# A change to a kernel

A Trainium2 kernel in Tile for eight cores. Each change is traced through the code before it is run; then its result is given, and at the end why.

## The inputs

From the reference program:

~~~python
kernel_name = 'mk_macaron_d1_jaxref_r4_c71fda'
_drawn_inputs = setup_float32
def setup_float32(seed: int=0):
    np.random.seed(seed)
    _w = jnp.asarray
    def _L0_attn_setup():
        import jax, jax.numpy as jnp
        import numpy as np
        D_MODEL = 256
        key = jax.random.key(0)
        kx, kq, kk, kv, ko = jax.random.split(key, 5)
        s = 1.0 / np.sqrt(D_MODEL)
        return {'x': jax.random.normal(kx, (4, 1024, D_MODEL), dtype=jnp.float32), 'W_q': jax.random.normal(kq, (D_MODEL, D_MODEL), dtype=jnp.float32) * s, 'W_k': jax.random.normal(kk, (D_MODEL, D_MODEL), dtype=jnp.float32) * s, 'W_v': jax.random.normal(kv, (D_MODEL, D_MODEL), dtype=jnp.float32) * s, 'W_o': jax.random.normal(ko, (D_MODEL, D_MODEL), dtype=jnp.float32) * s}
    _L0_attn_in = _L0_attn_setup()
    def _L0_ffn_setup():
        import jax, jax.numpy as jnp
        import numpy as np
        B, S, H, FF, E = (4, 1024, 256, 1024, 8)
        EPS = 1e-05
        key = jax.random.key(0)
        ks = jax.random.split(key, 8)
        std = 0.02
        return {'x': jax.random.normal(ks[0], (B, S, H), jnp.float32), 'norm_weight': jnp.ones((H,), jnp.float32), 'router_w': jax.random.normal(ks[1], (E, H), jnp.float32) * std, 'router_b': jnp.zeros((E,), jnp.float32), 'fc1_w': jax.random.normal(ks[2], (E, FF, H), jnp.float32) * std, 'fc1_b': jnp.zeros((E, FF), jnp.float32), 'fc2_w': jax.random.normal(ks[3], (E, H, FF), jnp.float32) * std, 'fc2_b': jnp.zeros((E, H), jnp.float32)}
    _L0_ffn_in = _L0_ffn_setup()
    _d = {'L0_attn_x': _L0_attn_in['x'], 'L0_attn_W_q': _L0_attn_in['W_q'], 'L0_attn_W_k': _L0_attn_in['W_k'], 'L0_attn_W_v': _L0_attn_in['W_v'], 'L0_attn_W_o': _L0_attn_in['W_o'], 'L0_ffn_norm_weight': _L0_ffn_in['norm_weight'], 'L0_ffn_router_w': _L0_ffn_in['router_w'], 'L0_ffn_router_b': _L0_ffn_in['router_b'], 'L0_ffn_fc1_w': _L0_ffn_in['fc1_w'], 'L0_ffn_fc1_b': _L0_ffn_in['fc1_b'], 'L0_ffn_fc2_w': _L0_ffn_in['fc2_w'], 'L0_ffn_fc2_b': _L0_ffn_in['fc2_b']}
    _x0 = _d['L0_attn_x']
    _d['L0_attn_x'] = jax.random.normal(jax.random.fold_in(jax.random.key(0), 1), (32, 512, 256), dtype=_x0.dtype)
    del _x0
    return _d
def setup_float32(seed=0):
    import zlib
    import numpy as np
    out = dict(_drawn_inputs(seed))
    spreads = {'L0_ffn_norm_weight': (1.0, 0.2),
     'L0_ffn_router_b': (0.0, 0.525),
     'L0_ffn_fc1_b': (0.0, 0.276),
     'L0_ffn_fc2_b': (0.0, 0.1)}
    factors = {}
    for name, (base, spread) in spreads.items():
        noise = np.random.default_rng([zlib.crc32(name.encode()), seed]).standard_normal(out[name].shape)
        drawn = base * np.exp(spread * noise) if base else spread * noise
        out[name] = jnp.asarray(drawn.astype(out[name].dtype))
    for name, factor in factors.items():
        out[name] = (out[name] * factor).astype(out[name].dtype)
    return out
def setup_inputs():
    return {k: jnp.asarray(v).astype(jnp.bfloat16) for k, v in setup_float32(0).items()}
~~~

## The kernel

This version passes the check below. Parts that the changes do not touch are left out, as marked.

~~~python
import numpy as np
import ml_dtypes
import concourse.bass as bass
import concourse.tile as tile
from concourse import mybir
from concourse.libnrt import ArmIdentity, PhysicalAddress
from concourse.kernels.custom_comms.operand import get_peer_info
F32 = mybir.dt.float32
BF = mybir.dt.bfloat16
F16 = mybir.dt.float16
I32 = mybir.dt.int32
I16 = mybir.dt.int16
U32 = mybir.dt.uint32
ACT = mybir.ActivationFunctionType
OP = mybir.AluOpType
AX = mybir.AxisListType
P = 128
NT = 16
H = 256
FF = 1024
NE = 8
HW = H + 4 * NE
NTOK = 16384
K_SEL = 2048
RG = [list(range(8))]
GROUPS = [dict(j0=0, nj=12, C=256, M=128, nt=2, nhi=8), dict(j0=12, nj=4, C=96, M=96, nt=1, nhi=3)]
BND = [-64.0, -12.0, -5.0, -3.4, -2.6, -2.0, -1.4, -0.7, 0.0]
COARSE = 3
REFINE = 6
BIG = 16384.0
TSET = "natural_log_exp_and_others"
def input_shard_spec():
    c = ("core_a", "core_b", "hbm")
    return {"L0_attn_x": (c, None, None), "L0_ffn_fc1_w": (c, None, None), "L0_ffn_fc2_w": (c, None, None)}
def _consts():
# ... lines 36 to 55 left out
    rowt = np.tile(row[None], (P, 1))
    tid = np.zeros((P, NT))
    reset = np.ones((P, NE, NT))
    cap = np.zeros((P, NT))
    for g in GROUPS:
        for jl in range(g["nj"]):
            tid[:, g["j0"] + jl] = jl * P + p + 1
            cap[:, g["j0"] + jl] = g["C"] // 32
        reset[:, :, g["j0"]] = 0.0
    diag = (p[:, None, None] // 32 == np.arange(4)[None, :, None]) * np.ones((1, 1, 24))
    parts = [rowt[:, 0:7], rowt[:, 7:14], rowt[:, 14:21], rowt[:, 21:28], rowt[:, 28:36], tid,
# ... lines 67 to 71 left out
def nosync(tc, frm, to, why):
    tc.add_manual_dep(frm.ins, to.ins.name, mybir.DependencyInfo(mybir.DependencyClass.NoSync, mybir.DependencyReason.DATA), reason=why)
def kernel(tc, ins, outs):
# ... lines 75 to 78 left out
    with ExitStack() as st:
        def pool(name, bufs=1, space=None):
            kw = {} if space is None else dict(space=space)
            return st.enter_context(tc.tile_pool(name=name, bufs=bufs, **kw))
        PS = bass.MemoryType.PSUM
# ... lines 84 to 94 left out
        k.psm = pool("psm", 1, PS)
        _body(tc, nc, ins, outs, k)
def _body(tc, nc, ins, outs, k):
    v, s, g, t, sy = nc.vector, nc.scalar, nc.gpsimd, nc.tensor, nc.sync
    k.pid_sp, k.pid_act = sy.partition_id(), s.partition_id()
    cb_np, shift_np, iota_np, cf_np, offs = _consts()
    s.preload_act_table_set(TSET)
    cb = k.con.tile([P, 3 * P + 14], BF, name="cb")
    k.krow = cb[0:2, 3 * P:]
    s.dma_start(out=cb[:], in_=nc.inline_tensor(cb_np, name="kcb")[:, :])
    xt = k.res.tile([P, NT, H], BF, name="xt", tag="xa")
    xr = ins["L0_attn_x"][:, :, :].rearrange("b s h -> (b s) h").rearrange("(j p) h -> p j h", p=P)
    for q in range(4):
        sy.dma_start(out=xt[:, 4 * q:4 * q + 4, :], in_=xr[:, 4 * q:4 * q + 4, :])
    rwb = k.rt.tile([NE, H], BF, name="rwb")
    s.dma_start(out=rwb[:], in_=ins["L0_ffn_router_w"][:, :])
    nwb = k.rt.tile([NE, H], BF, name="nwb")
    s.dma_start(out=nwb[:], in_=ins["L0_ffn_norm_weight"][:].unsqueeze(0).to_broadcast([NE, H]))
    rbb = k.rt.tile([P, NE], BF, name="rbb")
    s.dma_start(out=rbb[:], in_=ins["L0_ffn_router_b"][:].unsqueeze(0).to_broadcast([P, NE]))
    rows = k.rt.tile([66, P], BF, name="rows")
    sy.dma_start(out=rows[64:66, :], in_=ins["L0_ffn_norm_weight"][:].rearrange("(k p) -> k p", p=P))
    sy.dma_start(out=rows[0:64, :], in_=ins["L0_ffn_fc1_b"][:, :].rearrange("e (f p) -> (e f) p", p=P))
    raw1 = k.wk.tile([P, 8, H], BF, name="raw1", tag="hT0")
    sy.dma_start(out=raw1[:], in_=ins["L0_ffn_fc1_w"][0, :, :].rearrange("(f p) h -> p f h", p=P))
    cf = k.con.tile([P, cf_np.shape[1]], F32, name="cf")
    s.dma_start(out=cf[:], in_=nc.inline_tensor(cf_np, name="kcf")[:, :])
    raw2 = k.wk.tile([P, 2, FF], BF, name="raw2", tag="hT0")
    sy.dma_start(out=raw2[:], in_=ins["L0_ffn_fc2_w"][0, :, :].rearrange("(q p) f -> p q f", p=P))
    shift = k.con.tile([P, 4, P], F16, name="shift")
    sy.dma_start(out=shift[:].rearrange("p a b -> p (a b)"), in_=nc.inline_tensor(shift_np, name="kshift")[:, :])
    iota = k.con.tile([P, 40 * NT + 512], F16, name="iota")
    sy.dma_start(out=iota[:], in_=nc.inline_tensor(iota_np, name="kiota")[:, :].to_broadcast([P, 40 * NT + 512]))
    k.b2 = k.con.tile([P, NE, H], BF, name="b2")
    k.load_b2 = lambda: sy.dma_start(out=k.b2[:], in_=ins["L0_ffn_fc2_b"][:, :].rearrange("(o e) h -> o e h", o=1).to_broadcast([P, NE, H]))
    W = {}
    for n in "qkvo":
        W[n] = k.wk.tile([P, 2, H], BF, name=f"W{n}", tag="uT", bufs=4)
        sy.dma_start(out=W[n][:], in_=ins[f"L0_attn_W_{n}"][:, :].rearrange("(a p) d -> p a d", p=P))
    k.warm_rhs = cb[:, 0:3 * P]
    k.ident, k.ustr, k.cmask = cb[:, 0:P], cb[:, P:2 * P], cb[:, 2 * P:3 * P]
# ... lines 136 to 138 left out
    k.ident_f = k.con.tile([P, P], F32, name="ident_f")
    v.tensor_copy(out=k.ident_f[:], in_=k.ident)
    k.ones = k.con.tile([P, P], BF, name="ones")
    v.memset(k.ones[:], 1.0)
    k.ones_f = k.con.tile([P, P], F32, name="ones_f")
    v.memset(k.ones_f[:], 1.0)
    k.epsr = k.con.tile([P, 1], F32, name="epsr")
    v.memset(k.epsr[:], 1e-10)
    k.nhalf = k.con.tile([P, P], BF, name="nhalf")
    v.memset(k.nhalf[:], -0.5)
    rwf = k.rt.tile([NE, H], F32, name="rwf")
    rsum = k.rt.tile([NE, 1], F32, name="rsum")
# ... lines 151 to 153 left out
    k.rw2 = k.con.tile([P, 2, 2, NE], BF, name="rw2")
    prw = k.psm.tile([P, 2, NE], F32, name="prw", tag="pm2")
    for kk in range(2):
        t.transpose(prw[:, kk, :], rwf[:, kk * P:(kk + 1) * P], k.ident_f[0:NE, 0:NE])
    v.tensor_copy(out=k.rw2[:, :, 0, :], in_=prw[:])
    v.tensor_tensor(out=k.rw2[:, :, 1, :], in0=prw[:], in1=k.rw2[:, :, 0, :], op=OP.subtract)
    k.rb = rbb
    k.acc = [k.dram.tile([12 * P, H], BF, name=f"acc{l}") for l in range(2)]
    k.xnD = [k.dram.tile([NT * P, HW], I16, name=f"xn{l}") for l in range(2)]
    k.ovD = [k.dram.tile([NT * P, H], BF, name=f"ov{l}") for l in range(2)]
    k.lgp = k.psm.tile([P, NT, NE], F32, name="lgp0", tag="pm")[:]
    mv, bsall = stat_tiles(k, "r0", NT)
    wmine = [k.wk.tile([P, FF], BF, name=f"wmine{q}", tag="zT", bufs=4) for q in range(4)]
    def prep(q):
        pt = k.pst.tile([P, FF], BF, name="ptw", tag="pt")
        if q < 2:
            for f in range(8):
                t.transpose(pt[:, f * P:(f + 1) * P], raw1[:, f, q * P:(q + 1) * P], k.ident)
            s.activation(out=wmine[q][:], in_=pt[:], func=ACT.Copy, scale=k.b1[:, 64 + q:65 + q])
        else:
            for f in range(4):
                for c in range(2):
                    t.transpose(pt[:, f * H + c * P:f * H + (c + 1) * P], raw2[:, c, ((q - 2) * 4 + f) * P:((q - 2) * 4 + f + 1) * P], k.ident)
            s.copy(out=wmine[q][:], in_=pt[:])
    for b in range(2):
        route_pre(nc, k, xt, b, bsall)
    prow = k.pst.tile([P, 66], BF, name="prow", tag="pt")
    t.transpose(prow[:], rows[:], k.ident[0:66, 0:66])
    k.b1 = k.con.tile([P, 66], F32, name="b1")
# ... lines 183 to 187 left out
    k.wall = k.wts.tile([P, NE, 4, FF], BF, name="wall")
    def attn_weights():
        k.M = k.wts.tile([P, 2, H], BF, name="Mqk")
        k.N = k.wts.tile([P, 2, H + 3 * NE], BF, name="Nvo")
        for dm in range(2):
            ps = k.psh.tile([P, H], F32, name="psM", tag="ph")
# ... lines 194 to 196 left out
        pt = k.pst.tile([P, 2, 2, P], BF, name="ptwo", tag="pt")
# ... lines 198 to 200 left out
        woT = k.raw.tile([P, 2, H + NE], BF, name="woT")
        s.copy(out=woT[:, :, 0:H], in_=pt[:].rearrange("p m a c -> p m (a c)"))
        for m in range(2):
            ps = k.psh.tile([P, NE], F32, name="psr", tag="ph")
# ... lines 205 to 210 left out
        for dm in range(2):
            ps = k.psh.tile([P, H + NE], F32, name="psN", tag="ph")
# ... lines 213 to 218 left out
    x1 = k.res.tile([P, NT, H], BF, name="x1", tag="xb")
    ar = k.acc[0][:, :].rearrange("(j p) h -> p j h", p=P)
    st = {}
    def first_half(e):
        if e == 0:
            for b in range(3):
                sy.dma_start(out=x1[:, 4 * b:4 * b + 4, :], in_=ar[:, 4 * b:4 * b + 4, :])
            st["t"] = stat_tiles(k, "a0", 12)
        elif e < 5:
            for j in range(3 * e - 3, 3 * e):
                nc.vector.bn_stats(out=st["t"][1][:, j, :], in_=x1[:, j, :])
        elif e == 5:
            st[0] = att_stats(nc, k, x1, 0, 12, *st["t"])
    ffn_b(tc, nc, k, r1, 0, xt, x1, first_half)
    x2 = k.res.tile([P, NT, H], BF, name="x2", tag="xa")
    lraw = k.rt.tile([P, NT, NE], F32, name="lraw")
# ... lines 235 to 238 left out
    st[3] = att_stats(nc, k, x1, 12, 4)
# ... lines 240 to 253 left out
    sy.dma_start(out=k.acc[1][:, :].rearrange("(j p) h -> p j h", p=P), in_=x2[:, 0:12, :])
    r2 = route(tc, nc, k, x2, mv2, 1)
    ffn_a(tc, nc, k, r2, 1, x2)
    x3 = k.res.tile([P, 4, H], BF, name="x3")
    ffn_b(tc, nc, k, r2, 1, x2, x3)
    send_out(tc, nc, k, x2, x3, outs)
def send_out(tc, nc, k, x2, x3, outs):
    s, sy = nc.scalar, nc.sync
    NP = 3
    flat = lambda a: a.rearrange("p j h -> p (j h)")
    xb = k.res.tile([P, NT, H], BF, name="evx", tag="xb")
    lands = [flat(x2[:, 4 * i:4 * i + 4, :]) for i in range(3)] + [flat(xb[:, 4 * i:4 * i + 4, :]) for i in range(4)]
    for tag, n in (("zT", 4), ("uT", 4), ("gv", 4), ("z", 2)):
        lands += [k.wk.tile([P, 4 * H], BF, name=f"ev{tag}{i}", tag=tag, bufs=n)[:] for i in range(n)]
    evA = [None] + [lands[NP * r:NP * r + NP] for r in range(7)]
    hts = [k.wk.tile([P, 8, H], BF, name=f"evh{i}", tag="hT0") for i in range(2)]
    evB = [None] + [k.dram.tile([P, 4 * H], BF, name=f"evB{r}")[:, :] for r in range(1, 4)]
    evB += [flat(hts[i // 2][:, 4 * (i % 2):4 * (i % 2) + 4, :]) for i in range(4)]
    of = outs[0][:, :, :].rearrange("(r b) s h -> r (b s) h", r=8)
    def bits(core):
        pa = PhysicalAddress.from_phys(core)
        return bin(get_peer_info(pa, root(core)).peer_dma_mask).count("1")
    def root(core):
        arm = arms[core]
        return next(q.pa for q in arms.values() if q.logical == arm.logical - arm.logical % 8)
# ... lines 279 to 300 left out
    sy.dma_start(out=of[0, 0:12 * P, :], in_=k.acc[1][:, :], cond=(k.pid_sp == 0))
    for r, b in [(1, b) for b in range(NP)] + [(r, b) for b in range(NP) for r in others]:
        sy.dma_start(out=rows(r, b), in_=evA[r][b], cond=(k.pid_sp == 0))
    for r in range(8):
        sy.dma_start(out=of[r, 12 * P:, :].rearrange("(j p) h -> p j h", p=P),
                     in_=x3[:] if r == 0 else evB[r].rearrange("p (j h) -> p j h", h=H), cond=(k.pid_sp == 0))
def stat_tiles(k, name, n):
    mv = k.rt.tile([P, 2, n], F32, name=f"mv{name}", tag=f"mv{n}", bufs=2)
    bs = k.rt.tile([P, n, 6], F32, name=f"bs{name}", tag=f"bs{n}", bufs=2)
    return mv, bs
def finish_stats(nc, k, mv, bs, n, scale, bias, newton=False):
    v = nc.vector
    tmp = k.wk.tile([P, 3, n], F32, name="stmp", tag=f"stmp{n}")
# ... lines 314 to 317 left out
    if newton:
        va = k.wk.tile([P, n], F32, name="va", tag=f"va{n}")
        v.tensor_scalar(out=va[:], in0=tmp[:, 1, :], scalar1=bias, scalar2=None, op0=OP.add)
        yi = k.wk.tile([P, n], I32, name="yi", tag=f"yi{n}")
        v.tensor_scalar(out=yi[:], in0=va[:].bitcast(I32), scalar1=1, scalar2=None, op0=OP.logical_shift_right)
        y = k.wk.tile([P, n], F32, name="yn", tag=f"yn{n}")[:]
        v.tensor_scalar(out=y.bitcast(I32), in0=yi[:], scalar1=-1.0, scalar2=float(0x5f3759df), op0=OP.mult, op1=OP.add)
        for it in range(3):
            q = k.wk.tile([P, n], F32, name="qn", tag=f"qn{n}")
            v.tensor_tensor(out=q[:], in0=y, in1=y, op=OP.mult)
            q2 = k.wk.tile([P, n], F32, name="q2n", tag=f"q2n{n}")
            v.scalar_tensor_tensor(out=q2[:], in0=q[:], scalar=-0.5, in1=va[:], op0=OP.mult, op1=OP.mult)
            y2 = mv[:, 1, :] if it == 2 else k.wk.tile([P, n], F32, name="yn", tag=f"yn{n}")[:]
# ... lines 331 to 337 left out
def route_pre(nc, k, x, b, bsall):
# ... lines 339 to 341 left out
    pt = k.pst.tile([P, 4, 2, P], BF, name="pt", tag="pt")
    for jj in range(4):
        for kk in range(2):
            t.transpose(pt[:, jj, kk, :], x[:, 4 * b + jj, kk * P:(kk + 1) * P], k.ident)
    xT = k.wk.tile([P, 4, 2, P], BF, name="xT", tag="z")
    s.copy(out=xT[:], in_=pt[:])
    for jj in range(4):
        n = 0
        for kk in range(2):
            for hl in range(2):
                t.matmul(k.lgp[:, 4 * b + jj, :], lhsT=xT[:, jj, kk, :], rhs=k.rw2[:, kk, hl, :], start=(n == 0), stop=(n == 3))
                n += 1
def route(tc, nc, k, x, mv, l, share=None):
    v, s, g, t, sy = nc.vector, nc.scalar, nc.gpsimd, nc.tensor, nc.sync
    lg = k.rt.tile([P, NE, NT], F32, name="lg")
    lgv = lg[:].rearrange("p e j -> p j e")
    v.tensor_tensor(out=lgv, in0=k.lgp, in1=mv[:, 1, :].unsqueeze(2).to_broadcast([P, NT, NE]), op=OP.mult)
    v.tensor_tensor(out=lgv, in0=lgv, in1=k.rb[:].unsqueeze(1).to_broadcast([P, NT, NE]), op=OP.add)
    mx = k.rt.tile([P, NT], F32, name="mx")
    v.tensor_reduce(out=mx[:], in_=lgv, axis=AX.X, op=OP.max)
    v.tensor_tensor(out=lgv, in0=lgv, in1=mx[:].unsqueeze(2).to_broadcast([P, NT, NE]), op=OP.subtract)
    ex = k.rt.tile([P, NE, NT], F32, name="ex")
    s.activation(out=ex[:], in_=lg[:], func=ACT.Exp)
    sm = k.rt.tile([P, NT], F32, name="sm")
    v.tensor_reduce(out=sm[:], in_=ex[:].rearrange("p e j -> p j e"), axis=AX.X, op=OP.add)
    lns = k.rt.tile([P, NT], F32, name="lns")
    s.activation(out=lns[:], in_=sm[:], func=ACT.Ln)
    lp = k.rt.tile([P, NE, NT], F32, name="lp")
    v.tensor_tensor(out=lp[:], in0=lg[:], in1=lns[:].unsqueeze(1).to_broadcast([P, NE, NT]), op=OP.subtract)
    ptl = k.psm.tile([P, P], F32, name="ptl", tag="pm2")
    t.transpose(ptl[:], lp[:].rearrange("p e j -> p (e j)"), k.ident_f[:])
    lpT = k.rt.tile([P, P], F32, name="lpT")
    lpc = v.tensor_copy(out=lpT[:], in_=ptl[:])
    xn = k.res.tile([P, NT, HW], I16, name="xn", tag="xb")
    pr = k.rt.tile([P, NE, NT], F32, name="pr")
# ... lines 377 to 379 left out
    for j in range(NT):
        on_v = j % 5 != 4 and j % 3 != 1 if share else j % 16 in (0, 2, 4, 7, 9, 12, 14)
        xi = (v if on_v else g).tensor_scalar(out=xn[:, j, 0:H].bitcast(BF), in0=x[:, j, :], scalar1=mv[:, 0, j:j + 1], scalar2=mv[:, 1, j:j + 1], op0=OP.subtract, op1=OP.mult)
        if on_v and not share:
            nosync(tc, xi, lpc, "the exchange first")
    def write_xn(after):
        for gi, gr in enumerate(GROUPS):
            d = sy.dma_start(out=k.xnD[l][gr["j0"] * P:(gr["j0"] + gr["nj"]) * P, :].rearrange("(j p) h -> p j h", p=P), in_=xn[:, gr["j0"]:gr["j0"] + gr["nj"], :])
            tc.add_manual_dep(d.ins, after.ins.name, mybir.DependencyInfo(mybir.DependencyClass.Sync, mybir.DependencyReason.DATA), reason="the exchange first")
    vals = k.rt.tile([P, P], F32, name="vals")
    thrs = k.rt.tile([1, NE], F32, name="thrs")
    thrf = k.rt.tile([1, NE], F32, name="thrf")
    so = [vals[:], thrs[:], thrf[:]] + ([share[0][:]] if share else [])
    cm = tc.collective(replica_groups=RG, shared_outs=so, sems=5)
    cc = cm.__enter__()
    ra, rc, rf, rw1, rw2 = cc.sems
    inc = {rw1: 0, rw2: 0}
    def send_weights(pieces):
        for q, h in pieces if share else ():
            sem = (rw1, rw2)[q // 2]
            hs = slice(h * FF // 2, (h + 1) * FF // 2)
            inc[sem] += cc.remote_dma_broadcast_einops(share[0][:, :, q, hs], share[1][q][:, hs], remote_sem=sem, repeat="R p f -> S p R f")
# ... lines 402 to 410 left out
    steps = search(tc, nc, k, vals, write_xn, warm)
    thr, last = next(steps)
    ic = cc.remote_dma_broadcast_einops(thrs[:], thr[:], remote_sem=rc, repeat="R p c -> S p (R c)")
    send_weights([(2, 0), (2, 1), (3, 0)])
    cc.wait_inc(rc, ic, acquire=[thrs[:]])
    next(steps)
    pth = k.psm.tile([P, NE], F32, name="pth", tag="pm")
    pth_mm = t.matmul(pth[:], lhsT=k.ones_f[0:1, :], rhs=thrs[:], start=True, stop=True)
    warm.then(pth_mm)
    thb = k.rt.tile([P, 1, NE], F32, name="thb")
    def close():
        fin, end = r["fin"]
        i = cc.remote_dma_broadcast_einops(thrf[:], fin[:], remote_sem=rf, repeat="R p c -> S p (R c)")
        send_weights([(3, 1)])
        if share:
            cc.wait_inc(rw1, inc[rw1], acquire=[share[0][:, :, 0:2, :]])
            cc.wait_inc(rw2, inc[rw2], acquire=[share[0][:, :, 2:4, :]])
        cc.wait_inc(rf, i, acquire=[thrf[:]])
        cm.__exit__(None, None, None)
        pf = k.psh.tile([P, NE], F32, name="pthf", tag="ph")
        r["thf"] = t.matmul(pf[:], lhsT=k.ones_f[0:1, :], rhs=thrf[:], start=True, stop=True)
        s.copy(out=thb[:, 0, :], in_=pf[:])
    sel = k.rt.tile([P, NE, NT], BF, name="sel")
    v.tensor_tensor(out=sel[:], in0=lp[:], in1=pth[:].unsqueeze(2).to_broadcast([P, NE, NT]), op=OP.is_ge)
    sel2 = sel[:].rearrange("p e j -> p (e j)")
    csm = k.rt.tile([P, NE * NT], F32, name="csm")
    v.tensor_tensor_scan(out=csm[:], data0=k.reset, data1=sel2, initial=0.0, op0=OP.mult, op1=OP.add)
    cse = k.rt.tile([P, NE * NT], BF, name="cse")
    v.tensor_tensor(out=cse[:], in0=csm[:], in1=sel2, op=OP.subtract)
    prk = k.psm.tile([P, NE * NT], F32, name="prk", tag="pm2")
    warm.then(t.matmul(prk[:], lhsT=k.ustr, rhs=sel2, start=True, stop=False))
    lastp = t.matmul(prk[:], lhsT=k.ones[:], rhs=cse[:], start=False, stop=True)
    tv = k.rt.tile([P, NE, NT], F16, name="tv")
    v.tensor_tensor(out=tv[:], in0=sel[:], in1=k.tid.unsqueeze(1).to_broadcast([P, NE, NT]), op=OP.mult)
    rki = k.rt.tile([P, NE * NT], I32, name="rki")
    v.tensor_copy(out=rki[:], in_=prk[:])
    loi = k.rt.tile([P, NE * NT], I32, name="loi")
    v.tensor_scalar(out=loi[:], in0=rki[:], scalar1=31, scalar2=None, op0=OP.bitwise_and)
    lof = k.rt.tile([P, NE, NT], F16, name="lof")
    v.tensor_copy(out=lof[:].rearrange("p e j -> p (e j)"), in_=loi[:])
    hii = k.rt.tile([P, NE * NT], I32, name="hii")
    v.tensor_scalar(out=hii[:], in0=rki[:], scalar1=5, scalar2=None, op0=OP.logical_shift_right)
    hif = k.rt.tile([P, NE, NT], F16, name="hif")
    v.tensor_copy(out=hif[:].rearrange("p e j -> p (e j)"), in_=hii[:])
    r = dict(idxg=k.rt.tile([P, NE, 3], U32, name="idxg"), idxs=k.rt.tile([P, NE, 2], U32, name="idxs"),
             thb=thb, tid1=k.rt.tile([P, NE, 1], F32, name="tid1"))
    NJA = GROUPS[0]["nj"]
    ov = k.rt.tile([P, NE, NT], BF, name="ov")
    r["ov"] = ov
    def spill():
        oa = k.wk.tile([P, NE, NT], BF, name="oa", tag="oa", bufs=1)
        a = v.tensor_tensor(out=oa[:], in0=hif[:], in1=k.cap.unsqueeze(1).to_broadcast([P, NE, NT]), op=OP.is_ge)
        nosync(tc, a, r["rt"], "lists first")
        oc = k.wk.tile([P, 1], BF, name="oc", tag="oc", bufs=1)
        with nc.allow_low_precision(reason="counts up to 128 are exact in bf16"):
            r["ovi"] = v.scalar_tensor_tensor(out=ov[:], in0=oa[:], scalar=1.0, in1=sel[:], op0=OP.mult, op1=OP.mult, accum_out=oc[:])
        pf = k.psh.tile([1, 1], F32, name="pf", tag="ph")
        t.matmul(pf[:], lhsT=oc[:], rhs=k.ones[:, 0:1], start=True, stop=True)
        fl = k.rt.tile([1, 1], I32, name="fl")
        s.copy(out=fl[:], in_=pf[:])
        r["flag"] = nc.values_load(fl[0:1, 0:1], min_val=0, max_val=NTOK)
    r["spill"] = spill
    def onehots(e0, ec):
        es = slice(e0, e0 + ec)
        ohl = k.wk.tile([P, ec, 32, NT], F16, name="ohl", tag=f"ohl{ec}", bufs=1 if ec == 4 else 2)
        o = v.tensor_tensor(out=ohl[:], in0=k.iota32.rearrange("p (c j) -> p c j", j=NT).unsqueeze(1).to_broadcast([P, ec, 32, NT]),
                        in1=lof[:, es, :].unsqueeze(2).to_broadcast([P, ec, 32, NT]), op=OP.is_equal)
        if "rt" in r:
            nosync(tc, o, r["ovi"], "first chunk first")
        ohh = k.wk.tile([P, ec, 8, NT], F16, name="ohh", tag=f"ohh{ec}", bufs=1 if ec == 4 else 2)
        v.tensor_tensor(out=ohh[:], in0=k.iota8.rearrange("p (c j) -> p c j", j=NT).unsqueeze(1).to_broadcast([P, ec, 8, NT]),
                        in1=hif[:, es, :].unsqueeze(2).to_broadcast([P, ec, 8, NT]), op=OP.is_equal)
        return ohl, ohh
    def slots(e0, ec, ohl, ohh, behind=None):
        es = slice(e0, e0 + ec)
        rt = k.wk.tile([P, ec, 8, NT], F16, name="rt", tag=f"rt{ec}", bufs=1)
        r.setdefault("rt", v.tensor_tensor(out=rt[:], in0=ohh[:], in1=tv[:, es, :].unsqueeze(2).to_broadcast([P, ec, 8, NT]), op=OP.mult))
        M = 32 * ec
        lv = ohl[:].rearrange("p e c j -> p (e c) j")
        pl = k.psm.tile([M, ec, 12], F32, name="pl", tag="pm")
        for j in range(NJA):
            m = t.matmul(pl[:, :, 0:8], lhsT=lv[:, :, j], rhs=rt[:, :, :, j], start=(j == 0), stop=(j == NJA - 1))
            if j == 0 and behind is not None:
                nosync(tc, m, behind, "thresholds first")
        for j in range(NJA, NT):
            t.matmul(pl[:, :, 8:12], lhsT=lv[:, :, j], rhs=rt[:, :, 0:4, j], start=(j == NJA), stop=(j == NT - 1))
        ls = k.wk.tile([M, ec, 3, 4], F16, name="ls", tag=f"ls{ec}")
        dg = k.diag[0:M, :].rearrange("p (e c) -> p e c", c=24)[:, 0:ec, 0:12]
        v.tensor_tensor(out=ls[:].rearrange("p e q r -> p e (q r)"), in0=pl[:], in1=dg, op=OP.mult)
        pi = k.psm.tile([P, ec, 3], F32, name="pi", tag="pm2")
        for rr in range(4):
            r["lm"] = t.matmul(pi[:], lhsT=k.shift[0:M, rr, :], rhs=ls[:, :, :, rr], start=(rr == 0), stop=(rr == 3))
        ii = v.tensor_scalar(out=r["idxg"][:, es, 0:2], in0=pi[:, :, 0:2], scalar1=-1.0, scalar2=0.0, op0=OP.add, op1=OP.max)
        r.setdefault("first", ii)
        v.tensor_scalar(out=r["idxg"][:, es, 2:3], in0=pi[:, :, 2:3], scalar1=12.0 * P - 1, scalar2=12.0 * P, op0=OP.add, op1=OP.max)
        z0 = k.wk.tile([P, ec, 2], F32, name="z0", tag=f"z0{ec}")
        v.tensor_scalar(out=z0[:], in0=pi[:, :, 0:2], scalar1=0.5, scalar2=BIG, op0=OP.is_lt, op1=OP.mult)
        z1 = k.wk.tile([P, ec, 2], F32, name="z1", tag=f"z1{ec}")
        v.scalar_tensor_tensor(out=z1[:], in0=pi[:, :, 0:2], scalar=-1.0, in1=z0[:], op0=OP.add, op1=OP.add)
        v.tensor_copy(out=r["idxs"][:, es, :], in_=z1[:])
        v.tensor_copy(out=r["tid1"][:, es, :], in_=pi[:, :, 2:3])
    oh0 = onehots(0, 2)
    next(steps)
    slots(0, 2, *oh0)
    r["fin"] = next(steps)
    nosync(tc, s.preload_act_table_set("gelu_and_others"), r["fin"][1][1], "after the search")
    def weights():
        w = k.wk.tile([P, NE, NT], F32, name="w", tag="w", bufs=1)
        v.tensor_tensor(out=w[:], in0=lp[:], in1=thb[:, 0, :].unsqueeze(2).to_broadcast([P, NE, NT]), op=OP.is_ge)
        v.tensor_tensor(out=w[:], in0=w[:], in1=pr[:], op=OP.mult)
        gs = k.wk.tile([P, NT], F32, name="gs", tag="gs", bufs=1)
        v.tensor_reduce(out=gs[:], in_=w[:].rearrange("p e j -> p j e"), axis=AX.X, op=OP.add)
        v.tensor_scalar(out=gs[:], in0=gs[:], scalar1=1e-9, scalar2=2.0, op0=OP.max, op1=OP.mult)
        v.reciprocal(out=gs[:], in_=gs[:])
        wt = k.wk.tile([P, NE, NT], F16, name="w16", tag="w16", bufs=1)
        v.tensor_tensor(out=wt[:], in0=w[:], in1=gs[:].unsqueeze(1).to_broadcast([P, NE, NT]), op=OP.mult)
        return wt
    def more(e0, ec):
        slots(e0, ec, *onehots(e0, ec), r["fin"][1][0] if e0 == 2 else r["thf"])
    r["more"] = more
    r["close"] = close
    r["warm"] = warm
    r["weights"] = weights
    return r
class Warm:
    def __init__(self, tc, nc, k):
        self.tc, self.nc, self.k, self.last = tc, nc, k, None
    def __call__(self, after, n):
        k = self.k
        ps = k.psy.tile([P, 3 * P], F32, name="pwarm", tag="py")
        for i in range(n):
            m = self.nc.tensor.matmul(ps[:], lhsT=k.ident, rhs=k.warm_rhs, start=True, stop=True)
            nosync(self.tc, m, after, "keep the clock up")
            after = m
        self.last = after
    def then(self, inst):
        if self.last is not None:
            nosync(self.tc, inst, self.last, "after the warm-up")
        self.last = None
def search(tc, nc, k, vals, after_first, warm):
    v, s, t, g = nc.vector, nc.scalar, nc.tensor, nc.gpsimd
    last = [None, None]
    def count(T, early=True, on_v=4):
        cntd = k.wk.tile([P, 4], BF, name="cntd", tag="cntd")
        cnta = k.wk.tile([P, 7], BF, name="cnta", tag="cnta")
        pc = (k.psm if early else k.psh).tile([P, 7], F32, name="pc", tag="pm" if early else "ph")
        warm.then(t.matmul(pc[:], lhsT=k.ones[0:2, :], rhs=k.krow[:, 4 - on_v:11 - on_v], start=True, stop=False))
        with nc.allow_low_precision(reason="counts up to 128 are exact in bf16"):
            for i in range(on_v, 7):
                scr = k.wk.tile([P, P], BF, name="scra", tag="scra")
                last[1] = s.activation(out=scr[:], in_=vals[:], func=ACT.Sign, scale=-1.0, bias=T[:, i:i + 1], accum_out=cnta[:, i:i + 1])
            for i in range(on_v):
                scr = k.wk.tile([P, P], BF, name="scr", tag="scr")
                v.tensor_scalar(out=scr[:], in0=vals[:], scalar1=T[:, i:i + 1], scalar2=None, op0=OP.is_ge, op1=OP.add, accum_out=cntd[:, i:i + 1])
        if on_v:
            t.matmul(pc[:, 0:on_v], lhsT=k.ones[:], rhs=cntd[:, 0:on_v], start=False, stop=False)
        last[0] = t.matmul(pc[:, on_v:7], lhsT=k.nhalf[:], rhs=cnta[:, on_v:7], start=False, stop=True)
        return pc
    pc = count(k.T0)
    j1 = k.wk.tile([P, 7], F32, name="j1", tag="j1")
    lw = k.wk.tile([P, 2], F32, name="lw", tag="lw")
    jj = v.scalar_tensor_tensor(out=j1[:], in0=pc[:], scalar=0.0, in1=k.db, op0=OP.is_ge, op1=OP.mult, accum_out=lw[:, 0:1])
    after_first(jj)
    j2 = k.wk.tile([P, 7], F32, name="j2", tag="j1")
    v.scalar_tensor_tensor(out=j2[:], in0=pc[:], scalar=0.0, in1=k.dw, op0=OP.is_ge, op1=OP.mult, accum_out=lw[:, 1:2])
    lo = k.wk.tile([P, 1], F32, name="lo", tag="lo")
    v.tensor_scalar(out=lo[:], in0=lw[:, 0:1], scalar1=BND[0], scalar2=None, op0=OP.add)
    st = k.wk.tile([P, 8], F32, name="st", tag="st")
    v.scalar_tensor_tensor(out=st[:], in0=lw[:, 1:2].to_broadcast([P, 8]), scalar=BND[1] - BND[0], in1=k.pw, op0=OP.add, op1=OP.mult)
    T = k.wk.tile([P, 7], F32, name="T", tag="T")
    v.tensor_scalar(out=T[:], in0=k.j7, scalar1=st[:, 0:1], scalar2=lo[:, 0:1], op0=OP.mult, op1=OP.add)
    for n in range(REFINE):
        base = k.wk.tile([P, 7], F32, name="base", tag="base")
        if n + 1 < REFINE:
            v.tensor_scalar(out=base[:], in0=k.j7, scalar1=st[:, n + 1:n + 2], scalar2=lo[:, 0:1], op0=OP.mult, op1=OP.add)
        pc = count(T, n < COARSE, 4 if n <= COARSE else 0)
        s7 = k.wk.tile([P, 8], F32, name="s7", tag="s7")
        lo_in = lo
        v.tensor_scalar(out=s7[:, 0:7], in0=pc[:], scalar1=0.0, scalar2=None, op0=OP.is_ge, op1=OP.add, accum_out=s7[:, 7:8])
        if n + 1 < REFINE:
            T = k.wk.tile([P, 7], F32, name="T", tag="T")
            v.scalar_tensor_tensor(out=T[:], in0=st[:, n:n + 1].to_broadcast([P, 7]), scalar=s7[:, 7:8], in1=base[:], op0=OP.mult, op1=OP.add)
            lo2 = k.wk.tile([P, 1], F32, name="lo2", tag="lo")
            v.tensor_scalar(out=lo2[:], in0=st[:, n:n + 1], scalar1=s7[:, 7:8], scalar2=lo[:, 0:1], op0=OP.mult, op1=OP.add)
            lo = lo2
        if n + 1 >= COARSE:
            thr = None
            if n + 1 in (COARSE, REFINE):
                thr = k.rt.tile([1, 1], F32, name=f"thr{n}")
                v.scalar_tensor_tensor(out=thr[:], in0=st[0:1, n:n + 1], scalar=s7[0:1, 7:8], in1=lo_in[0:1, :], op0=OP.mult, op1=OP.add)
            yield thr, last
def mlp_in(tc, nc, k, gr, gi, e, xgs, r):
    v, s, g, t = nc.vector, nc.scalar, nc.gpsimd, nc.tensor
    M, nt, C = gr["M"], gr["nt"], gr["C"]
    xeT = k.wk3.tile([P, 2, C], BF, name="xeT", tag=f"xeT{gi}")
    for i in range(nt):
        pt = k.pst.tile([P, 2, M], BF, name="ptx", tag="pt")
        for kk in range(2):
            tr = t.transpose(pt[:, kk, :], xgs[0:M, i, kk * P:(kk + 1) * P].bitcast(BF), k.ident[0:M, 0:M])
            r["warm"].then(tr)
        (s.copy if gi == 0 and e < 2 else v.tensor_copy)(out=xeT[:, :, i * M:(i + 1) * M], in_=pt[:])
    hT = k.wk.tile([P, 8, C], BF, name="hT", tag=f"hT{gi}")
    G = 512 // C // 2 * 2
    for f0 in range(0, 8, G):
        ph = k.psh.tile([P, G, C], F32, name="ph", tag="ph")
        for f in range(f0, f0 + G):
            for kk in range(2):
                t.matmul(ph[:, f - f0, :], lhsT=k.wall[:, e, kk, f * P:(f + 1) * P], rhs=xeT[:, kk, :], start=(kk == 0), stop=(kk == 1))
        for f in range(f0, f0 + G):
            k.gelus.append(s.activation(out=hT[:, f, :], in_=ph[:, f - f0, :], func=ACT.Gelu, bias=k.b1[:, e * 8 + f:e * 8 + f + 1]))
    return hT
def mlp_out(tc, nc, k, gr, gi, e, hT, wt, out_tiles):
    v, t = nc.vector, nc.tensor
    M, nt = gr["M"], gr["nt"]
    w = lambda i: wt[0:M, i:i + 1]
    f2 = k.wall[:, e, 2:4, :].rearrange("p a (f h) -> p (a f) h", h=H)
    for i in range(nt):
        b2w = k.wk3.tile([P, H], BF, name="b2w", tag="b2w")
        v.tensor_scalar(out=b2w[0:M, :], in0=k.b2[0:M, e, :], scalar1=w(i), scalar2=None, op0=OP.mult)
        py = k.psy.tile([M, H], F32, name="py", tag="py")
        for f in range(8):
            k.last_fc2 = t.matmul(py[:], lhsT=hT[:, f, i * M:(i + 1) * M], rhs=f2[:, f, :], start=(f == 0), stop=(f == 7))
        v.scalar_tensor_tensor(out=out_tiles[i][0:M, :], in0=py[:], scalar=w(i), in1=b2w[0:M, :], op0=OP.mult, op1=OP.add)
def gather(nc, k, src, idx, M, xg):
    return nc.gpsimd.indirect_dma_start(out=xg[0:M, :], out_offset=None, in_=src, in_offset=bass.IndirectOffsetOnAxis(ap=idx, axis=0))
def slot_weights(nc, k, r, xg, M, n, pe, name):
    v = nc.vector
    lp, pr = xg[0:M, :, H:H + 2 * NE].bitcast(F32), xg[0:M, :, H + 2 * NE:].bitcast(F32)
    ge = k.wk3.tile([P, n, NE], F32, name="ge", tag=f"ge{n}", bufs=2)
    v.tensor_tensor(out=ge[0:M], in0=lp, in1=r["thb"][0:M].to_broadcast([M, n, NE]), op=OP.is_ge)
    v.tensor_tensor(out=ge[0:M], in0=ge[0:M], in1=pr, op=OP.mult)
    gs = k.wk3.tile([P, n], F32, name="gs", tag=f"gs{n}", bufs=2)
# ... lines 643 to 645 left out
    wt = k.wk3.tile([P, n], F32, name=name, tag=f"wt{n}", bufs=3)
# ... lines 647 to 649 left out
def ffn_a(tc, nc, k, r, l, x):
    g = nc.gpsimd
    gr = GROUPS[0]
    M, nt = gr["M"], gr["nt"]
    k.gelus = []
    def get(e):
        xg = k.wk3.tile([P, nt, HW], I16, name="xg", tag="xgA", bufs=3)
        for i in range(nt):
            k.last_get = gather(nc, k, k.xnD[l][:, :], r["idxg"][0:M, e, i:i + 1], M, xg[:, i, :])
        return xg
    xgs = [get(0), get(1)]
    r["spill"]()
    r["close"]()
    overflow(tc, nc, k, r, l, x)
    r["more"](2, 2)
    r["warm"](r["lm"], 2)
    h = mlp_in(tc, nc, k, gr, 0, 0, xgs[0], r)
    if l == 0:
        tc.add_manual_dep(k.load_b2().ins, r["first"].ins.name, mybir.DependencyInfo(mybir.DependencyClass.Sync, mybir.DependencyReason.DATA), reason="lists first")
        base = nc.sync.dma_start(out=k.acc[l][:, :].rearrange("(j p) h -> p j h", p=P), in_=x[:, 0:12, :])
        tc.add_manual_dep(base.ins, k.gelus[0].ins.name, mybir.DependencyInfo(mybir.DependencyClass.Sync, mybir.DependencyReason.DATA), reason="weights first")
    prev = []
    for e in range(NE):
        wt = slot_weights(nc, k, r, xgs[e], M, nt, lambda p: [p[:, :, e]], "wtA")
        hn = mlp_in(tc, nc, k, gr, 0, e + 1, xgs[e + 1], r) if e + 1 < NE else None
        if e == 0:
            r["more"](4, 4)
        if e + 2 < NE:
            xgs.append(get(e + 2))
        ys = [k.wk3.tile([P, H], BF, name="ys", tag="ys", bufs=6) for _ in range(nt)]
        mlp_out(tc, nc, k, gr, 0, e, h, wt, ys)
        h = hn
        sc = []
        for i in range(nt):
            sc.append(g.indirect_dma_start(out=k.acc[l][:, :], out_offset=bass.IndirectOffsetOnAxis(ap=r["idxs"][0:M, e, i:i + 1], axis=0),
                                           in_=ys[i][0:M, :], in_offset=None, bounds_check=gr["nj"] * P - 1, oob_is_err=False, compute_op=OP.add))
        for a in sc:
            for b in prev:
                tc.add_manual_dep(a.ins, b.ins.name, mybir.DependencyInfo(mybir.DependencyClass.Sync, mybir.DependencyReason.DATA), reason="experts add in turn")
        prev = sc
        if nt > 1:
            tc.declare_no_dep(sc[1].ins, sc[0].ins, reason="two slot tiles of one expert hold different tokens")
def overflow(tc, nc, k, r, l, x):
    v, s, g, t, sy = nc.vector, nc.scalar, nc.gpsimd, nc.tensor, nc.sync
    with tc.If(r["flag"] > 0, preferred_fallthrough_block=False):
        wo = k.wk.tile([P, NE * NT], F32, name="wo", tag="wo", bufs=1)
        v.tensor_tensor(out=wo[:], in0=r["weights"]()[:].rearrange("p e j -> p (e j)"), in1=r["ov"][:].rearrange("p e j -> p (e j)"), op=OP.mult)
        with tc.For_i(0, NT, 1) as j:
            xg = k.wk3.tile([P, H], BF, name="xg", tag="ys", bufs=6)
            sy.dma_start(out=xg[:], in_=k.xnD[l][bass.ds(j * P, P), 0:H].bitcast(BF))
            xeT = k.wk3.tile([P, 2, P], BF, name="xeT", tag="xeT0")
            pt = k.pst.tile([P, 2, P], BF, name="ptx", tag="pt")
            for kk in range(2):
                t.transpose(pt[:, kk, :], xg[:, kk * P:(kk + 1) * P], k.ident)
            v.tensor_copy(out=xeT[:], in_=pt[:])
            ya = k.wk3.tile([P, H], F32, name="ya", tag="ya", bufs=1)
            v.memset(ya[:], 0.0)
            with tc.For_i(0, NE, 1) as e:
                hT = k.wk.tile([P, 8, P], BF, name="hT", tag="hT0")
                for f0 in range(0, 8, 4):
                    ph = k.psh.tile([P, 4, P], F32, name="ph", tag="ph")
                    for f in range(f0, f0 + 4):
                        for kk in range(2):
                            t.matmul(ph[:, f - f0, :], lhsT=k.wall[:, bass.ds(e, 1), kk, f * P:(f + 1) * P].rearrange("p o c -> p (o c)"), rhs=xeT[:, kk, :], start=(kk == 0), stop=(kk == 1))
                    for f in range(f0, f0 + 4):
                        s.activation(out=hT[:, f, :], in_=ph[:, f - f0, :], func=ACT.Gelu, bias=k.b1[:, bass.ds(e * 8 + f, 1)])
                py = k.psy.tile([P, H], F32, name="py", tag="py")
                for f in range(8):
                    t.matmul(py[:], lhsT=hT[:, f, :], rhs=k.wall[:, bass.ds(e, 1), 2 + f // 4, (f % 4) * H:(f % 4 + 1) * H].rearrange("p o c -> p (o c)"), start=(f == 0), stop=(f == 7))
                yb = k.wk3.tile([P, H], F32, name="yb", tag="yb", bufs=1)
                v.tensor_tensor(out=yb[:], in0=py[:], in1=k.b2[:, bass.ds(e, 1), :].rearrange("p o c -> p (o c)"), op=OP.add)
                v.scalar_tensor_tensor(out=ya[:], in0=yb[:], scalar=wo[:, bass.ds(e * NT + j, 1)], in1=ya[:], op0=OP.mult, op1=OP.add)
            yo = k.wk3.tile([P, H], BF, name="yo", tag="ys", bufs=6)
            v.tensor_copy(out=yo[:], in_=ya[:])
            sy.dma_start(out=k.ovD[l][bass.ds(j * P, P), :], in_=yo[:])
        ad = k.wk.tile([P, 8, H], BF, name="ad", tag="hT0")
        for b in range(4):
            a = ad[:, 4 * (b % 2):4 * (b % 2) + 4, :]
            sy.dma_start(out=a, in_=k.ovD[l][512 * b:512 * b + 512, :].rearrange("(j p) h -> p j h", p=P))
            if b < 3:
                g.dma_start(out=k.acc[l][512 * b:512 * b + 512, :].rearrange("(j p) h -> p j h", p=P), in_=a, accum_op=OP.add)
            else:
                v.tensor_tensor(out=x[:, 12:16, :], in0=x[:, 12:16, :], in1=a, op=OP.add)
def ffn_b(tc, nc, k, r, l, x, xo, midway=None):
    v, t = nc.vector, nc.tensor
    gr = GROUPS[1]
    M = gr["M"]
    xg = k.wk3.tile([P, NE, HW], I16, name="xgB", tag="xgB", bufs=1)
    for e in range(NE):
        nosync(tc, gather(nc, k, k.xnD[l][:, :], r["idxg"][0:M, e, 2:3], M, xg[:, e, :]), k.last_get, "the A half first")
    xgs = [xg[:, e:e + 1, :] for e in range(NE)]
    wt = slot_weights(nc, k, r, xg, M, NE, lambda p: [p[:, e, e:e + 1] for e in range(NE)], "wtB")
    pcs = [k.psm.tile([P, 2, H], F32, name=f"pcb{h}", tag=("pm", "pm2")[h]) for h in range(2)]
    for h in range(2):
        nosync(tc, t.matmul(pcs[h][:].rearrange("p a c -> p (a c)"), lhsT=k.ident, rhs=x[:, 12 + 2 * h:14 + 2 * h, :].rearrange("p a c -> p (a c)"), start=True, stop=False),
               k.last_fc2, "the A half first")
    h = mlp_in(tc, nc, k, gr, 1, 0, xgs[0], r)
    for e in range(NE):
        hn = mlp_in(tc, nc, k, gr, 1, e + 1, xgs[e + 1], r) if e + 1 < NE else None
        if midway is not None:
            midway(e)
        ys = k.wk3.tile([P, H], BF, name="ysb", tag="ysb")
        mlp_out(tc, nc, k, gr, 1, e, h, wt[:, e:e + 1], [ys])
        h = hn
        pb = k.wk3.tile([P, 4 * P], BF, name="pb", tag="pb")
        v.tensor_scalar(out=pb[0:M, :], in0=k.iota512[0:M, :], scalar1=r["tid1"][0:M, e, 0:1], scalar2=None, op0=OP.is_equal)
        mm = []
        for j in range(4):
            mm.append(t.matmul(pcs[j // 2][:, j % 2, :], lhsT=pb[0:M, j * P:(j + 1) * P], rhs=ys[0:M, :], start=False, stop=(e == NE - 1 and j % 2 == 1)))
            if j % 2:
                nosync(tc, mm[j], mm[j - 1], "the odd tile closes the bank's group")
    jo = xo.shape[1] - 4
    for h in range(2):
        v.tensor_copy(out=xo[:, jo + 2 * h:jo + 2 * h + 2, :], in_=pcs[h][:])
def att_stats(nc, k, x1, j0, n, mv=None, bs=None):
    v = nc.vector
    if mv is None:
        mv, bs = stat_tiles(k, f"a{j0}", n)
        for j in range(n):
            v.bn_stats(out=bs[:, j, :], in_=x1[:, j0 + j, :])
    finish_stats(nc, k, mv, bs, n, 1.0, 1e-5, newton=True)
    sd = k.wk.tile([P, n], F32, name="sd", tag=f"sd{n}", bufs=1)
    v.reciprocal(out=sd[:], in_=mv[:, 1, :])
    return mv, sd
def att_norm(nc, k, x1, b, mv, sd):
    z = k.wk.tile([P, 4, H], BF, name="z", tag="z")
    for j in range(4):
        m = (4 * b + j) % 12 if b < 3 else j
        (nc.gpsimd if b in (1, 2) else nc.vector).tensor_scalar(out=z[:, j, :], in0=x1[:, 4 * b + j, :], scalar1=mv[:, 0, m:m + 1], scalar2=mv[:, 1, m:m + 1], op0=OP.subtract, op1=OP.mult)
    return z
def att_pre(tc, nc, k, b, z, sd):
    v, s, t = nc.vector, nc.scalar, nc.tensor
    zT = k.wk.tile([P, 2, 4 * P], BF, name="zT", tag="zT", bufs=4)
    pt = k.pst.tile([P, 2, 4 * P], BF, name="ptz", tag="pt")
    for kk in range(2):
        for j in range(4):
            t.transpose(pt[:, kk, j * P:(j + 1) * P], z[:, j, kk * P:(kk + 1) * P], k.ident)
    s.copy(out=zT[:], in_=pt[:])
    uT = k.wk.tile([P, 2, 4 * P], BF, name="uT", tag="uT", bufs=4)
    for m in range(2):
        ps = k.psh.tile([P, 4 * P], F32, name="psu", tag="ph")
        for kk in range(2):
            t.matmul(ps[:], lhsT=k.M[:, kk, m * P:(m + 1) * P], rhs=zT[:, kk, :], start=(kk == 0), stop=(kk == 1))
        s.copy(out=uT[:, m, :], in_=ps[:])
    gv = k.wk.tile([P, 4, H + NE], BF, name="gv", tag="gv", bufs=4)
    zr = k.wk.tile([P, 4, 2 * NE], F32, name="zr", tag="zr", bufs=4)
    for j in range(4):
        ps = k.psy.tile([P, H + 3 * NE], F32, name="psg", tag="py")
        for kk in range(2):
            t.matmul(ps[:], lhsT=zT[:, kk, j * P:(j + 1) * P], rhs=k.N[:, kk, :], start=(kk == 0), stop=(kk == 1))
        s.copy(out=gv[:, j, :], in_=ps[:, 0:H + NE])
        v.tensor_scalar(out=zr[:, j, :], in0=ps[:, H + NE:], scalar1=sd[:, j:j + 1], scalar2=None, op0=OP.mult)
    zs = k.wk.tile([P, 4, NE], F32, name="zs", tag="zs", bufs=4)
    nc.gpsimd.tensor_tensor(out=zs[:], in0=zr[:, :, 0:NE], in1=zr[:, :, NE:], op=OP.add)
    return zT, uT, gv, zs
def att_scores(tc, nc, k, i, zT, uT):
    v, s, t = nc.vector, nc.scalar, nc.tensor
    n = (i + 1) * P
    ps = (k.psh if i % 2 else k.psm).tile([P, n], F32, name="psS", tag=("pm", "ph", "pm2", "ph")[i])
    for kk in range(2):
        t.matmul(ps[:], lhsT=uT[:, kk, i * P:(i + 1) * P], rhs=zT[:, kk, 0:n], start=(kk == 0), stop=False)
    t.matmul(ps[:, i * P:n], lhsT=k.ident, rhs=k.cmask, start=False, stop=True)
    nm = k.wk3.tile([P, 1], F32, name="nm", tag="nm")
    v.tensor_reduce(out=nm[:], in_=ps[:], axis=AX.X, op=OP.max, negate=True)
    pe = k.wk3.tile([P, 4 * P], BF, name="pe", tag="pe", bufs=3)
    rsum = k.wk3.tile([P, 1], F32, name="rsm", tag="rsm")
    ex = s.activation(out=pe[:, 0:n], in_=ps[:], func=ACT.Exp, bias=nm[:, 0:1], accum_out=rsum[:, 0:1])
    nosync(tc, ex, k.pre_exp, "one table set for the softmax")
    rinv = k.wk3.tile([P, 1], F32, name="rinv", tag="rinv")
    v.reciprocal(out=rinv[:], in_=rsum[:])
    return pe, rinv
def att_out(tc, nc, k, x1, x2, n, lraw, bsall, pe, rinv, gv, zs):
    v, s, t = nc.vector, nc.scalar, nc.tensor
    j0, i = n - n % 4, n % 4
    ptp = k.pst.tile([P, 4, P], BF, name="ptp", tag="pt")
    for kb in range(i + 1):
        t.transpose(ptp[:, kb, :], pe[:, kb * P:(kb + 1) * P], k.ident)
    pT = k.wk3.tile([P, 4, P], BF, name="pT", tag="pT", bufs=3)
    s.copy(out=pT[:, 0:i + 1, :], in_=ptp[:, 0:i + 1, :])
    po = k.psy.tile([P, H + NE], F32, name="po", tag="py")
    for kb in range(i + 1):
        t.matmul(po[:], lhsT=pT[:, kb, :], rhs=gv[:, kb, :], start=(kb == 0), stop=(kb == i))
    v.scalar_tensor_tensor(out=x2[:, j0 + i, :], in0=po[:, 0:H], scalar=rinv[:, 0:1], in1=x1[:, j0 + i, :], op0=OP.mult, op1=OP.add)
    v.scalar_tensor_tensor(out=lraw[:, j0 + i, :], in0=po[:, H:], scalar=rinv[:, 0:1], in1=zs[:, i, :], op0=OP.mult, op1=OP.add)
    v.bn_stats(out=bsall[:, j0 + i, :], in_=x2[:, j0 + i, :])
~~~

## The check

Each version is built for the chip and then run in the instruction-level simulator with its race detector on. The run must end, and the outputs must be finite and agree with the reference within bounds. A version can fail by a data race, a semaphore race, a deadlock, NaN or inf, wrong values, a read of memory that it has not written, or a refusal by the build. The simulator fills memory that was never written with NaN and refuses most reads of bytes that still belong to an earlier tile. Tile gives a tile its slot at its first write; tiles of one tag take their slots in the order in which the code first writes them, while other ready work may be reordered; a deadlock over slots is found when the kernel is built.

## Change 1, to the kernel above

~~~diff
--- before.py
+++ after.py
@@ -23,7 +23,7 @@
 NTOK = 16384
 K_SEL = 2048
 RG = [list(range(8))]
-GROUPS = [dict(j0=0, nj=12, C=256, M=128, nt=2, nhi=8), dict(j0=12, nj=4, C=96, M=96, nt=1, nhi=3)]
+GROUPS = [dict(j0=0, nj=12, C=128, M=128, nt=1, nhi=4), dict(j0=12, nj=4, C=64, M=64, nt=1, nhi=2)]
 BND = [-64.0, -12.0, -5.0, -3.4, -2.6, -2.0, -1.4, -0.7, 0.0]
 COARSE = 3
 REFINE = 6
~~~

### Trace

1. The diff has one hunk, the `GROUPS` line.
 - Group A: `C` 256 to 128, `nt` 2 to 1, `nhi` 8 to 4. This touches `cap`, the shapes under `xgA`, `xeT0`, `hT0`, `ge1`/`gs1`/`wt1`, the PSUM tile `ph`, and the loops over `nt`.
 - Group B: `C` and `M` 96 to 64, `nhi` 3 to 2. This touches `cap`, `xeT1`, `hT1`, `ph`, `ptx`, `py` and the row ranges `0:M`.

2. PSUM shapes in `mlp_in`, from `G = 512 // C // 2 * 2`.
 - Group A: G is 4, and `ph` is 4*128*4 = 2048 bytes, with f0 = 0 and 4.
 - Group B: G is 8, and `ph` is 8*64*4 = 2048 bytes, with f0 = 0 only.
 - Each is exactly one 2 KiB bank. Each f finishes kk = 0, 1 before the next f starts, so a later `start` clears no open sum. The step closes.

3. SBUF shapes. `hT` for A is 8*128*2 = 2048 bytes, under `raw1` on the same tag at 4096. `xeT` for A becomes 512 bytes, equal to the overflow tile on `xeT0`. The other tiles shrink, so space closes.

4. Operands with M = 64. The transpose takes `xgs[0:64, ...]` with `k.ident[0:64, 0:64]`. The second product contracts over P, and `pb[0:64]` meets `ys[0:64]`. All start at partition 0, so these are legal.

5. Lists. `slots` still builds eight hi columns for A and four for B. A now gathers only `idxg[0:128, e, 0:1]`, which is hi 0..3. B gathers `idxg[0:64, e, 2:3]`, which is hi 0..1. `cap` is `g["C"] // 32`, so 4 and 2. `spill` marks `hif >= cap`, and those are exactly the dropped slots. No selected token is lost at this point, provided that `overflow` works.

6. Is `overflow` now entered? `K_SEL` is 2048 per expert over eight cores, so some core holds at least 256 selected tokens of an expert if the threshold keeps at least `K_SEL`. The capacity is 128 + 64 = 192 per expert and core, so at least 64 spill there. The expected count in A is 192 against 128, so practically every core spills. `oc` sums `ov`, the product with `k.ones` sums the partitions, and `flag > 0` holds. Under the old capacities, 256 and 96 against means of 192 and 64, the branch could stay untaken. Now it runs.

7. Who writes what the branch reads at l = 0?
 - `k.xnD[0]`: written by `write_xn` during `search`, before.
 - `k.wall`: the weight exchange is waited for in `close()`, which precedes `overflow`.
 - `thb` and `pr`: `thb` is copied in `close()`; the line that fills `pr` is left out.
 - `k.b2`: the only printed write is `k.load_b2()`. It is called in `ffn_a` under `if l == 0:`, after `overflow(tc, nc, k, r, l, x)` and after `mlp_in`.

8. Can the b2 load run ahead of the branch? Its manual dependency is on `r["first"]`, from the first `slots`, which only delays it. In program order the branch reads `k.b2` first and the load writes later, so the tracked order is write after read. No printed line puts the load before the read. `k.b2` comes from `k.con` and has no earlier writer in print.

9. Following the value: `yb = py + k.b2[e]` reads never-written bytes, which the simulator holds as NaN. Then `ya = yb * wo + ya`. A zero `wo` does not help, since NaN times 0 is NaN. So every row of `ya` becomes NaN, then `yo`, then `ovD[0]`. For b = 3, `x[:, 12:16, :]` gets `a` added, and `ffn_b` multiplies that x through the identity into `pcs` and on to `x1`. NaN therefore reaches the output path.

10. A second fault lies in the same branch. For b < 3, `g.dma_start(..., accum_op=OP.add)` accumulates into `k.acc[0]`. The Trainium skill's DMA page says that an accumulate reads its destination. The printed base write of `acc[0]`, from `x[:, 0:12, :]`, comes after `overflow`. So the accumulate reads unwritten DRAM, and the base then overwrites the spilled contributions. Even with b2 loaded, tiles 0 to 11 would lose them.

11. At l = 1, `acc[1]` is written in `_body` before `route`, and b2 is loaded by then. That pass of the branch has neither fault.

12. The `nt > 1` guard skips `sc[1]`, and adds still chain through `prev`. One `xg` per `get` in three slots closes.

13. Weighing: the shapes are sound, but the smaller capacities send layer 0 into the overflow branch, which uses `k.b2` and `k.acc[0]` before they are filled. The b2 read comes first, on every schedule, and shows as NaN at the `yb` add. The lost spilled contributions rank second. A report naming the unwritten read itself is the nearest alternative. The forecast is NaN.

Verdict before the run: it produces NaN or inf (chance of passing: 4 in 100).

### Result

The version read memory that it had not written, or went out of bounds.

~~~text
concourse.bass_interp.WorkerFailure: Worker process crashed during simulation: 1 (exit code 1), 2 (exit code 1), 3 (exit code 1), 4 (exit code 1), 5 (exit code 1), 6 (exit code 1), 7 (exit code 1), 8 (exit code 1)
Worker 1 raised RuntimeError: Attempt to read data for sbuf tensor b2_160 (id: 17) accessed memory that's uninitialized
(The other workers' errors are in this exception's `raised`, and on stderr.)
~~~

## Trying a fix

Steps 7 and 8 already found it: the unwritten tile `b2_160` is `k.b2`, read in layer 0's branch before `k.load_b2()`. The same `if l == 0:` block holds step 10's late base write. Both must precede `overflow`; the base therefore cannot wait on `k.gelus[0]`.

~~~diff
--- before.py
+++ after.py
@@ -661,12 +661,12 @@
     r["spill"]()
     r["close"]()
+    if l == 0:
+        tc.add_manual_dep(k.load_b2().ins, r["first"].ins.name, mybir.DependencyInfo(mybir.DependencyClass.Sync, mybir.DependencyReason.DATA), reason="lists first")
+        base = nc.sync.dma_start(out=k.acc[l][:, :].rearrange("(j p) h -> p j h", p=P), in_=x[:, 0:12, :])
+        tc.add_manual_dep(base.ins, r["first"].ins.name, mybir.DependencyInfo(mybir.DependencyClass.Sync, mybir.DependencyReason.DATA), reason="lists first")
     overflow(tc, nc, k, r, l, x)
     r["more"](2, 2)
     r["warm"](r["lm"], 2)
     h = mlp_in(tc, nc, k, gr, 0, 0, xgs[0], r)
-    if l == 0:
-        tc.add_manual_dep(k.load_b2().ins, r["first"].ins.name, mybir.DependencyInfo(mybir.DependencyClass.Sync, mybir.DependencyReason.DATA), reason="lists first")
-        base = nc.sync.dma_start(out=k.acc[l][:, :].rearrange("(j p) h -> p j h", p=P), in_=x[:, 0:12, :])
-        tc.add_manual_dep(base.ins, k.gelus[0].ins.name, mybir.DependencyInfo(mybir.DependencyClass.Sync, mybir.DependencyReason.DATA), reason="weights first")
     prev = []
     for e in range(NE):
~~~

Both writes now precede the branch in program order, so its reads of `k.b2` and its accumulates into `k.acc[0]` wait for them. `r["first"]` exists once `route` returns, so the new dependency points backwards and no tile is added. The remaining risk is a fault further along the branch, in its dynamic loops or its DRAM accumulates, or rounding of the spilled tokens' extra additions. Neither shows in the printed lines, so a pass is likelier than not. Chance of passing: 70 in 100.

The patched version passed the check.

The run confirms that the check passes with both writes ahead of `overflow`; the patched version was not run on a chip. The patch cures the fault and keeps the new capacities. It gives up the base write's wait on `k.gelus[0]`, "weights first". The base write's move was not tested alone.

## Why change 1 failed

The deciding rule, that a read needs an earlier write in program order, comes from the message and the code's order. The old lists held 256 + 96 against a mean of 256 per expert and core, so very likely `flag` stayed 0 and the branch was not entered (the flag itself is not printed). A chip would be harmed: by the code's order it would add whatever bytes lie in that tile as the bias (not run).

The trace in hindsight. The cause was reached, but the form of failure was misjudged: the simulator refused the read, and no NaN got onward. Steps 6 to 8 decided it.

Step 9, "So every row of `ya` becomes NaN", is not what this run did: the reported error is raised on reading `b2`, so no `yb` result follows. Its last sentence, "NaN therefore reaches the output path", falls with it. Step 13, "shows as NaN at the `yb` add", missed likewise; its "nearest alternative" is what happened.

The sums recount correctly. The result bears out that worker 1 entered the branch, which step 6 argued on a threshold condition: the other printed read of `k.b2`, in `mlp_out`, stands after the load in program order. Step 7 left the writer of `pr` open; the message does not touch it.

Step 10's second fault was never shown by a run of its own. It follows from the code's order, and the patched version lacks it, since the base write of `acc[0]` now stands before the accumulates.

To carry over. When a change of capacities makes a rarely taken branch run, check for each buffer the branch reads that a write of it, before the branch or inside it, stands before the read in program order. A simulator that tracks unwritten bytes may refuse the read itself, before any NaN spreads.
